# A change to a kernel

A Trainium2 kernel in raw Bass. Each change is traced through the code before it is run; then its result is given, and at the end why.

## The inputs

From the reference program:

~~~python
kernel_name = 'mk_vit_tower_d1_tok_img768_r4_f1c994'
~~~

The reference program's inputs, by name, type and shape:

~~~text
x: float32 [64, 3, 96, 96]
L0_tok_W: float32 [192, 768]
L0_tok_b: float32 [192]
L0_tok_pos_emb: float32 [36, 192]
L0_attn_A_log: float32 [192, 16]
L0_attn_D_param: float32 [192]
L0_attn_W_bc: float32 [192, 32]
L0_attn_W_dt: float32 [192, 48]
L0_attn_W_dtp: float32 [48, 192]
L0_attn_b_dt: float32 [192]
L0_attn_rms_scale: float32 [192]
L0_ffn_Wg: float32 [192, 4]
L0_ffn_bg: float32 [4]
L0_ffn_Wge: float32 [4, 192, 8]
L0_ffn_bge: float32 [4, 8]
L0_ffn_W1: float32 [32, 192, 768]
L0_ffn_b1: float32 [32, 768]
L0_ffn_W2: float32 [32, 768, 192]
L0_ffn_b2: float32 [32, 192]
~~~

## The kernel

This version passes the check below. Parts that the changes do not touch are left out, as marked.

~~~python
from contextlib import ExitStack
import concourse.bass as bass
from concourse import mybir
F32 = mybir.dt.float32
F32R = mybir.dt.float32r
BF16 = mybir.dt.bfloat16
I32 = mybir.dt.int32
ACT = mybir.ActivationFunctionType
ALU = mybir.AluOpType
AX_X = mybir.AxisListType.X
LN2 = 0.6931471805599453
BATCH, CH, IMG, PATCH = 64, 3, 96, 16
HP = IMG // PATCH
WP = IMG // PATCH
SEQ = HP * WP
D = 192
# ... lines 17 to 20 left out
Q = 4
QB = BATCH // Q
QT = QB * SEQ
HT = QT // 2
TP = QB * HP
NCH = FLAT // 128
DB = D // 64
UC = 8
PAD = SEQ + 1
GROUPS, PER = 4, 8
NE = GROUPS * PER
M = 768
MC = M // 128
NR = GROUPS + NE
ROWW = D + NE
# ... lines 36 to 41 left out
MID = 2
DUPS = (("l", 0), ("l", 1), ("u", 0), ("u", 1), ("l", 2), ("u", 2))
WRING = 4
def tower(nc, t, out):
    ctx = ExitStack()
    with ctx:
# ... lines 48 to 51 left out
        rows_dram = nc.dram_tensor("rows_dram", (TOK + BLK, ROWW), F32, kind="Internal").ap()
        acc_dram = nc.dram_tensor("acc_dram", (TOK + BLK, D), F32, kind="Internal").ap()
        ps = ctx.enter_context(nc.psum_tensor("ps", [128, 8, 512], F32))
        ident = sb("ident", [128, 128])
        zero = sb("zero", [128, ROWW])
        iota = sb("iota", [128, 128])
        iota_p = sb("iota_p", [128, 1])
        tok_id = sb("tok_id", [TP, Q * WP])
        pad_id = sb("pad_id", [128, 1])
        carry = sb("carry", [128, NE])
        maskf = sb("maskf", [TP, Q * WP, NE])
        rank = sb("rank", [TP, Q * WP, NE])
# ... lines 64 to 85 left out
        b2 = sb("b2", [NE, D])
# ... lines 87 to 102 left out
        fs = sb("fs", [TP, WP, D])
        hs = sb("hs", [TP, WP, D])
# ... lines 105 to 132 left out
        h2 = hs
        row = sb("row", [TP, WP, ROWW])
# ... lines 135 to 146 left out
        grk = sb("grk", [TP, 2, WP, GROUPS])
        erk = spare(1536, 384).rearrange("p (a w e) -> p a w e", a=2, e=PER)
        gsel = sb("gsel", [TP, WP, GROUPS])
        esel = spare(1920, 192).rearrange("p (w e) -> p w e", e=PER)
        gz = sb("gz", [TP, WP])
        ez = sb("ez", [TP, WP * GROUPS])
        fac = sb("fac", [TP, WP, GROUPS])
        mask = sb("mask", [TP, WP + 1, NE], BF16)
        combt = xt[0:NE, 0]
        names = ("passed", "set_dve", "const_in", "pad_set", "made", "copied", "turned", "x_loaded", "x_split", "patch_t", "patch_c", "emb",
# ... lines 157 to 163 stand in the diff
        block = early.enter_context(nc.Block())
        NCONST = 19
        last_q = Q - 1
        NMADE = 24
        U = DB * UC
        ROUTE = 26
        HTS = HT // SEQ
        def tokens(ap, b=2):
            return ap.rearrange("p (s c) -> p s c", c=PAD)[:, :, 1:PAD]
        def by_block(x):
            return x[:].rearrange("p g (k c) -> p (g k) c", k=DB)
        def y_out(act, q, k):
            act.wait_ge(s["unit_y"], q * U + (k + 1) * UC)
            act.activation(yt[:, k, :].rearrange("p (b n) -> p b n", b=2), ps[0:64, 0:2, 0:HT], ACT.Copy)\
                .then_inc(s["y_c"], 1)
        def turn_tokens(pe, src, done="xn_t"):
            for g in range(WP):
                for kc, p in ((0, 128), (1, 64)):
                    last = pe.transpose(ps[0:p, 2 * kc + g // 3, (g % 3) * TP:(g % 3 + 1) * TP],
                                        src[:, g, 128 * kc:128 * kc + p], ident[0:TP, 0:TP])
            last.then_inc(s[done], 1)
        @block.sync
        def _(sp):
            n = [0]
            def load(dst, src):
                sp.dma_start(dst, src).then_inc(s["const_in"], 16)
                n[0] += 1
            img = t["x"].rearrange("(q b) c (h p) w -> q b h c (p w)", q=Q, h=HP)
# ... lines 192 to 208 left out
            load(b2[:], t["L0_ffn_b2"])
            sp.wait_ge(s["made"], 4)
            load(wdtp[0:RANK, :], t["L0_attn_W_dtp"])
            load(wdtp[64:65, :], t["L0_attn_b_dt"].rearrange("(a d) -> a d", a=1))
            assert n[0] == NCONST, n
            sp.dma_start(rows_dram[TOK:TOK + BLK, :], zero[:]).then_inc(s["pad_set"], 16)
            sp.dma_start(acc_dram[TOK:TOK + BLK, :], zero[:, 0:D]).then_inc(s["pad_set"], 16)
            def images(q):
                for c in range(CH):
                    src = img[q] if isinstance(q, int) else img[bass.ds(q, 1)].rearrange("a b h c n -> (a b) h c n")
                    sp.dma_start(x_in[:, c, :], src[:, :, c, :]).then_inc(s["x_loaded"], 16)
            def results(q):
# ... lines 221 to 233 stand in the diff
            images(1)
            with sp.Fori(0, last_q) as q:
                with sp.If(q < Q - 2):
                    sp.wait_ge(s["x_split"], (q + 2) * CH)
                    sp.sem_inc(s["passed"], 1)
# ... lines 239 to 244 stand in the diff
            def made(ins):
                n[0] += 1
                ins.then_inc(s["made"], 1)
                pool.wait_ge(s["made"], n[0])
            def cut(ap, pattern, base, mult, op=ALU.is_ge, fill=0.0):
                made(pool.affine_select(out=ap, in_=ap, compare_op=op, fill=fill, base=base,
                                        pattern=pattern, channel_multiplier=mult))
            made(pool.memset(zero[:], 0.0))
            made(pool.memset(zt[32:64, :], 0.0))
            made(pool.memset(zt[64:65, :], 1.0))
            made(pool.memset(wdtp[:], 0.0))
            made(pool.memset(ident[:], 0.0))
            cut(ident[:], [[-1, 128]], 0, 1, ALU.not_equal, 1.0)
# ... lines 258 to 274 left out
            cut(upper4[:], [[-1, GROUPS], [1, GROUPS]], -1, 0)
            pool.iota(rank_i[:], [[1, PER]], 0, 0, allow_small_or_imprecise_dtypes=True)
            pool.iota(iota[:], [[1, 128]], 0, 0, allow_small_or_imprecise_dtypes=True)
            pool.iota(iota_p[:], [[0, 1]], 0, 1, allow_small_or_imprecise_dtypes=True)
            pool.iota(pad_id[:], [[0, 1]], TOK + 1, 1, allow_small_or_imprecise_dtypes=True)
            pool.iota(tok_id[:], [[QT, Q], [1, WP]], 1, WP, allow_small_or_imprecise_dtypes=True)
            pool.memset(at[:], 0.0)
            pool.memset(wt[:], 0.0)
            pool.memset(dt_[:], 0.0)
# ... lines 284 to 296 stand in the diff
                def add_shifted(i):
                    pool.wait_ge(s["unit_w"], q * U + i + 1)
                    if i >= 2:
                        pool.wait_ge(s["unit_s"], q * U + i - 1)
                    pool.tensor_tensor(dt_[:, i % 2, 1:], wt[:, i % 2, 1:], wt[:, i % 2, :-1], ALU.add)\
                        .then_inc(s["unit_d"], 1)
                for i in range(U):
                    add_shifted(i)
                    if with_front:
# ... lines 306 to 312 stand in the diff
                units(q, True)
            units(last_q, False)
        @block.scalar
        def _(act):
            for j in range(NCH):
                act.wait_ge(s["turned"], j + 1)
                act.activation(w_t[:, j, :], ps[:, j % 4, 0:D], ACT.Copy).then_inc(s["copied"], 1)
            act.wait_ge(s["turned"], NCH + 1)
            act.wait_ge(s["set_dve"], 1)
            act.activation(abias[:], ps[:, 7, 0:UC * DB], ACT.Identity, bias=cols[:, 0:1], scale=-0.5)\
                .then_inc(s["copied"], 1)
            def split(q):
                act.wait_ge(s["x_loaded"], (q + 1) * 16 * CH)
                if not isinstance(q, int) or q >= 1:
                    act.wait_ge(s["emb"], q * WP)
                act.sem_inc(s["passed"], 1)
                for c in range(CH):
                    act.activation(x_p[:, :, c * PATCH * PATCH:(c + 1) * PATCH * PATCH].rearrange("r g (p v) -> r p g v", p=PATCH),
                                   x_in[:, c, :].rearrange("r (p g v) -> r p g v", p=PATCH, g=WP), ACT.Copy)\
                        .then_inc(s["x_split"], 1)
            def dup_hi(q, i):
                which, k = DUPS[i]
                act.wait_ge(s["dup_pe"], q * 6 + i + 1)
                act.activation({"l": rd, "u": ru}[which][:, k, :].rearrange("p (r b g) -> p b g r", b=2, g=3),
                               ps[:, MID:MID + 2, 0:HT].rearrange("p b (g r) -> p b g r", g=3), ACT.Copy)\
                    .then_inc(s["dup_hi"], 1)
            def front(q, i):
                if i < WP:
                    act.wait_ge(s["patch_t"], q * WP + i + 1)
                    act.activation(xt[:, i % 2].rearrange("p (b j) n -> p b (j n)", b=2), ps[:, MID:MID + 2, 0:HT], ACT.Copy)\
                        .then_inc(s["patch_c"], 1)
                if i == 6:
                    act.wait_ge(s["ln"], q * 3 + 2)
                    act.activation(sd[:], mv[:, :, 1], ACT.Sqrt, bias=cols[0:TP, 1:2]).then_inc(s["ln_act"], 1)
                if i in (9, 10):
                    kc, p = ((0, 128), (1, 64))[i - 9]
                    act.wait_ge(s["xn_t"], q * 2 + kc + 1)
                    act.activation(xnt[0:p, kc, :].rearrange("p (r b g) -> p b g r", b=2, g=3),
                                   ps[0:p, MID:MID + 2, 0:HT].rearrange("p b (g r) -> p b g r", g=3), ACT.Copy)\
                        .then_inc(s["xn_c"], 1)
                if i in (11, 12):
                    j = i - 11
                    act.wait_ge(s["rep_pe"], q * 2 + j + 1)
                    act.activation((next_b, next_c)[j][:].rearrange("p (b n) -> p b n", b=2), ps[:, MID:MID + 2, 0:HT], ACT.Copy)\
                        .then_inc(s["rep_act"], 1)
                if i == 13:
                    act.wait_ge(s["z_pe"], q + 1)
                    act.activation(zt[0:RANK].rearrange("p (b n) -> p b n", b=2), ps[0:RANK, MID:MID + 2, 0:HT], ACT.Copy)\
                        .then_inc(s["z_act"], 1)
                if i in (14, 15):
                    part = dl[:, 0:4, :] if i == 14 else dl[:, 4:6, :]
                    act.wait_ge(s["dt_pe"], q * 2 + i - 13)
                    act.activation(part.rearrange("p (b g) d -> p b (g d)", g=2),
                                   ps[0:TP, MID:MID + (2 if i == 14 else 1), 0:2 * D], ACT.Copy).then_inc(s["soft_act"], 1)
# ... lines 367 to 371 left out
                if i == 16:
                    act.wait_ge(s["soft_act"], q * 5 + 4)
                    act.activation(lg[:], ex[:], ACT.Ln, bias=1.0).then_inc(s["soft_act"], 1)
                if i == 17:
# ... lines 376 to 380 left out
                    act.activation(rs2[:], ss[:], ACT.Sqrt, scale=1.0 / D, bias=cols[0:TP, 2:3]).then_inc(s["rms_act"], 1)
                if i == 18:
                    act.wait_ge(s["rms_dve"], q * 2 + 2)
                    act.activation(th[:], w1m[:], ACT.Tanh, scale=1.0 / HALF, bias=cols[0:TP, 3:4]).then_inc(s["gate_act"], 1)
                if i == 19:
                    act.wait_ge(s["gate_act"], q * 3 + 1)
                    act.activation(two_l[:], by_block(th).unsqueeze(2).to_broadcast(twice), ACT.Ln,
                                   scale=HALF, bias=cen[0:TP, :]).then_inc(s["gate_act"], 1)
                    act.activation(sq[:], th[:], ACT.Sqrt, scale=HALF, bias=cen[0:TP, :]).then_inc(s["gate_act"], 1)
                if i == 20:
                    dup_hi(q, 0)
                if i == 21:
                    dup_hi(q, 1)
                    act.wait_ge(s["u_done"], q + 1)
                    act.activation(two_u[:], by_block(ex).unsqueeze(2).to_broadcast(twice), ACT.Copy).then_inc(s["two"], 1)
                if i == 22:
                    dup_hi(q, 2)
                if i == 23:
                    dup_hi(q, 3)
            def behind(q):
                dup_hi(q, 4)
                act.wait_ge(s["rep_act"], q * 2 + 2)
                if not isinstance(q, int):
                    act.wait_ge(s["unit_c"], q * U)
                act.activation(brep[:], next_b[:], ACT.Copy).then_inc(s["set_rep"], 1)
# ... lines 406 to 413 stand in the diff
                        decay(q, i + 1)
                    if i % UC == 1 and i > UC:
# ... lines 416 to 424 stand in the diff
                    act.wait_ge(s["unit_s"], q * U + i - 1)
                act.activation(tokens(at[:, i % 2]).rearrange("p (b s) c -> p b s c", b=2),
                               ps[:, 4:6, 0:HT].rearrange("p b (s c) -> p b s c", c=SEQ), ACT.Tanh,
                               scale=-0.5, bias=abias[:, i:i + 1]).then_inc(s["unit_a"], 1)
            def back(q):
                act.wait_ge(s["ln2"], q * 3 + 2)
                act.activation(sd[:], mv[:, :, 1], ACT.Sqrt, bias=cols[0:TP, 1:2]).then_inc(s["ln2_act"], 1)
                act.wait_ge(s["x2_t"], q + 1)
                for kc, p in ((0, 128), (1, 64)):
                    last = act.activation(xnt[0:p, kc, :].rearrange("p (b n) -> p b n", b=2),
                                          ps[0:p, 2 * kc:2 * kc + 2, 0:HT], ACT.Copy)
                last.then_inc(s["x2_c"], 1)
# ... lines 437 to 463 stand in the diff
            pe.wait_ge(s["made"], NMADE)
            for j in range(NCH):
                if j >= 4:
                    pe.wait_ge(s["copied"], j - 3)
                for a in range(2):
                    last = pe.transpose(ps[:, j % 4, a * 96:a * 96 + 96], w_in[:, a, j * 128:(j + 1) * 128], ident[0:96, 0:96])
                last.then_inc(s["turned"], 1)
            pe.transpose(ps[:, 7, 0:UC * DB], alog[:], ident[0:UC * DB, 0:UC * DB]).then_inc(s["turned"], 1)
            pe.wait_ge(s["copied"], NCH + 1)
            pe.wait_ge(s["set_dve"], 5)
            def dup(q, i):
                which, k = DUPS[i]
                if i == 0:
# ... lines 477 to 479 left out
                    pe.sem_inc(s["passed"], 1)
                if i == 2:
                    pe.wait_ge(s["two"], q + 1)
                if i > 0:
                    pe.wait_ge(s["dup_lo"], q * 6 + i)
                for g in range(WP):
                    last = pe.transpose(ps[:, MID + g // 3, (g % 3) * TP:(g % 3 + 1) * TP],
                                        {"l": two_l, "u": two_u}[which][:, g * DB + k].rearrange("p a c -> p (a c)"), ident[0:TP, 0:TP])
                last.then_inc(s["dup_pe"], 1)
            def embed(q, g):
                pe.wait_ge(s["patch_c"], q * WP + g + 1)
                for j in range(NCH):
                    last = pe.matmul(ps[0:TP, MID, 0:D], xt[:, g % 2, j, :], w_t[:, j, :], start=(j == 0), stop=(j == NCH - 1))
                last.then_inc(s["emb"], 1)
# ... lines 494 to 500 stand in the diff
                        last = pe.transpose(ps[:, MID + j // 3, (j % 3) * TP:(j % 3 + 1) * TP],
                                            x_p[:, i, j * 128:(j + 1) * 128], ident[0:TP, 0:TP])
                    last.then_inc(s["patch_t"], 1)
                if i == 8:
                    pe.wait_ge(s["xn_done"], q + 1)
                    pe.matmul(ps[0:TP, MID, 0:D], shift[:], xn[:, WP - 1, :], start=True, stop=True, skip_group_check=True)\
                        .then_inc(s["shifted"], 1)
                if i in (9, 10):
                    kc, p = ((0, 128), (1, 64))[i - 9]
# ... lines 510 to 513 left out
                    pe.sem_inc(s["passed"], 1)
                    for g in range(WP):
                        last = pe.transpose(ps[0:p, MID + g // 3, (g % 3) * TP:(g % 3 + 1) * TP],
                                            xn[:, g, 128 * kc:128 * kc + p], ident[0:TP, 0:TP])
                    last.then_inc(s["xn_t"], 1)
                if i in (11, 12):
# ... lines 520 to 524 left out
                    for b in range(2):
                        for kc, p in ((0, 128), (1, 64)):
                            last = pe.matmul(ps[:, MID + b, 0:HT], wrep[0:p, kc, j].rearrange("p a n -> p (a n)"),
                                             xnt[0:p, kc, b * HT:(b + 1) * HT], start=(kc == 0), stop=(kc == 1))
                    last.then_inc(s["rep_pe"], 1)
                if i == 13:
                    pe.wait_ge(s["rep_act"], q * 2 + 2)
                    for b in range(2):
                        for kc, p in ((0, 128), (1, 64)):
                            last = pe.matmul(ps[0:RANK, MID + b, 0:HT], wdt[0:p, kc, :], xnt[0:p, kc, b * HT:(b + 1) * HT],
                                             start=(kc == 0), stop=(kc == 1))
                    last.then_inc(s["z_pe"], 1)
                if i in (14, 15):
# ... lines 538 to 541 left out
                    for g in (range(0, 4) if i == 14 else range(4, WP)):
                        last = pe.matmul(ps[0:TP, MID + g % 4 // 2, (g % 2) * D:(g % 2 + 1) * D],
                                         zt[:].rearrange("p (r g) -> p g r", g=WP)[:, g, :], wdtp[:], start=True, stop=True)
                    last.then_inc(s["dt_pe"], 1)
                if i == 15:
                    for g in range(WP):
                        for kc, p in ((0, 128), (1, 64)):
                            last = pe.matmul(ps[0:TP, MID + 1, g * 32:g * 32 + 32],
# ... lines 550 to 554 left out
            def behind(q):
                dup(q, 4)
                dup(q, 5)
            def units(q, with_front):
                def spread(i):
                    k, c = divmod(i, UC)
                    for src, bank, free, done in ((ru, 6, "unit_w", "unit_ru"), (rd, 4, "unit_a", "unit_rd")):
                        if i >= 1:
                            pe.wait_ge(s[free], q * U + i)
                        for b in range(2):
                            last = pe.matmul(ps[:, bank + b, 0:HT], sel[:, c, :], src[:, k, b * HT:(b + 1) * HT], start=True, stop=True)
                        last.then_inc(s[done], 1)
                def gather_y(i):
                    k, c = divmod(i, UC)
                    pe.wait_ge(s["unit_c"], q * U + i + 1)
                    if c == 0 and k >= 1:
                        pe.wait_ge(s["y_c"], q * DB + k)
                    for b in range(2):
                        last = pe.matmul(ps[0:64, b, 0:HT], red[:, c, :], cs[:, i % 3, b * HT:(b + 1) * HT],
                                         start=(c == 0), stop=(c == UC - 1), skip_group_check=True)
                    last.then_inc(s["unit_y"], 1)
                pe.wait_ge(s["dup_lo"], (q + 1) * 6)
                spread(0)
                for i in range(U):
                    if i + 1 < U:
                        spread(i + 1)
                    if with_front:
                        front(q + 1, i)
                    if i >= 2:
# ... lines 584 to 593 stand in the diff
                pe.wait_ge(s["unit_a"], (q + 1) * U)
                pe.sem_inc(s["passed"], 1)
                for g in range(WP):
                    for k in range(DB):
# ... lines 598 to 603 stand in the diff
                turn_tokens(pe, row, "x2_t")
                pe.wait_ge(s["x2_c"], q + 1)
                for g in range(WP):
                    for kc, p in ((0, 128), (1, 64)):
                        last = pe.matmul(ps[0:TP, 7, g * NR:(g + 1) * NR], xnt[0:p, kc, g * TP:(g + 1) * TP], wrt[0:p, kc, :],
                                         start=(kc == 0), stop=(kc == 1), skip_group_check=True)
                last.then_inc(s["log_pe"], 1)
                pe.wait_ge(s["route"], q * ROUTE + ROUTE - 2)
                pe.matmul(ps[:, 2, 0:(WP + 1) * NE], tri[:], mask[:].rearrange("p g e -> p (g e)"), start=True, stop=False,
                          skip_group_check=True)
                for g in range(WP):
                    last = pe.matmul(ps[:, 2, (g + 1) * NE:(WP + 1) * NE], ones[:],
# ... lines 616 to 631 stand in the diff
                    embed(0, i)
            behind(0)
            with pe.Fori(0, last_q) as q:
                units(q, True)
# ... lines 636 to 641 stand in the diff
            def setup(ins):
                n[0] += 1
                ins.then_inc(s["set_dve"], 1)
            dve.memset(cols[:, 0:1], 0.5 * LN2)
            dve.memset(cols[:, 1:2], 1e-5)
            dve.memset(cols[:, 2:3], 1e-6)
            dve.memset(cen[:], CEN)
            setup(dve.memset(cols[:, 3:4], -CEN / HALF))
            dve.wait_ge(s["made"], NMADE)
            dve.wait_ge(s["const_in"], 16 * (NCONST))
# ... lines 652 to 656 left out
            setup(dve.tensor_tensor(pos[:].rearrange("p (g d) -> p g d", d=D), pos[:].rearrange("p (g d) -> p g d", d=D),
                                    b_in[:].unsqueeze(1).to_broadcast([TP, WP, D]), ALU.add))
            dve.wait_ge(s["set_dve"], 4)
            setup(dve.memset(cs[:, :, 0:1], 0.0))
            def moments(q, src, steps):
# ... lines 662 to 665 left out
                dve.sem_inc(s["passed"], 1)
# ... lines 667 to 676 left out
            def dup_lo(q, i):
                which, k = DUPS[i]
                dve.wait_ge(s["dup_hi"], q * 6 + i + 1)
                part = {"l": rd, "u": ru}[which][64:128, k, :].rearrange("p (r b g) -> p b g r", b=2, g=3)
                dve.tensor_tensor(part, ps[64:128, MID:MID + 2, 0:HT].rearrange("p b (g r) -> p b g r", g=3), part.bitcast(F32),
                                  ALU.subtract).then_inc(s["dup_lo"], 1)
            def front(q, i):
                if i < WP:
                    dve.wait_ge(s["emb"], q * WP + i + 1)
                    dve.tensor_tensor(h[:, i, :], ps[0:TP, MID, 0:D], pos[:, i * D:(i + 1) * D], ALU.add).then_inc(s["emb_sum"], 1)
# ... lines 687 to 691 left out
                if i == 8:
                    dve.wait_ge(s["xn_done"], q + 1)
                    dve.tensor_tensor(xs[:, 1:, :], xn[:, 1:, :], xn[:, :-1, :], ALU.add)
                    dve.wait_ge(s["shifted"], q + 1)
                    dve.tensor_tensor(xs[:, 0, :], ps[0:TP, MID, 0:D], xn[:, 0, :], ALU.add).then_inc(s["xs_done"], 1)
                if i == 16:
                    dve.wait_ge(s["soft_act"], q * 5 + 4)
                    dve.tensor_scalar(w1m[:], ex[:], 1.0, -1.0, ALU.add, ALU.add).then_inc(s["soft"], 1)
                    dve.wait_ge(s["soft"], q * 2 + 1)
                    dve.tensor_tensor(ab[:], w1m[:], ex[:], ALU.subtract).then_inc(s["soft"], 1)
                if i == 15:
                    dve.wait_ge(s["bc_pe"], q + 1)
                    dve.tensor_copy(bc[:], ps[0:TP, MID + 1, 0:WP * 32].rearrange("p (g n) -> p g n", g=WP)).then_inc(s["bc_dve"], 1)
# ... lines 705 to 707 left out
                    dve.tensor_reduce(cb[:], bcp[:], AX_X, ALU.add).then_inc(s["bc_dve"], 1)
                if i == 17:
                    dve.wait_ge(s["soft_act"], q * 5 + 5)
                    dve.scalar_tensor_tensor(out=dl[:], in0=dl[:], scalar=0.0, in1=lg[:], op0=ALU.max, op1=ALU.add)\
# ... lines 712 to 723 left out
                if i == 20:
                    dup_lo(q, 0)
# ... lines 726 to 729 left out
                if i == 21:
                    dup_lo(q, 1)
                if i == 22:
                    dup_lo(q, 2)
                    dve.wait_ge(s["u_done"], q + 1)
                    dve.wait_ge(s["skip_pool"], q * 2 + 2)
                    dve.sem_inc(s["passed"], 1)
                    for g in range(WP):
                        last = dve.scalar_tensor_tensor(out=fs[:, g, :], in0=ex[:, g, :], scalar=cb[:, g:g + 1], in1=fs[:, g, :],
                                                        op0=ALU.mult, op1=ALU.add)
                    last.then_inc(s["skip"], 1)
                if i == 23:
                    dup_lo(q, 3)
            def behind(q):
                dup_lo(q, 4)
                dup_lo(q, 5)
            def units(q, with_front):
                def inputs(i):
                    dve.wait_ge(s["unit_ru"], q * U + i + 1)
                    if i >= 2:
                        dve.wait_ge(s["unit_d"], q * U + i - 1)
                    dve.tensor_tensor(tokens(wt[:, i % 2]).rearrange("p (b s) c -> p b s c", b=2),
                                      ps[:, 6:8, 0:HT].rearrange("p b (s c) -> p b s c", c=SEQ),
                                      brep[:].rearrange("p (b s c) -> p b s c", b=2, c=SEQ), ALU.mult).then_inc(s["unit_w"], 1)
                def outputs(i):
                    dve.wait_ge(s["unit_s"], q * U + i + 1)
                    if i >= 3:
                        dve.wait_ge(s["unit_y"], q * U + i - 2)
                    dve.tensor_tensor(cs[:, i % 3, :].rearrange("p (s c) -> p s c", c=SEQ), tokens(s_t[:, i % 2]),
                                      crep[:].rearrange("p (s c) -> p s c", c=SEQ), ALU.mult).then_inc(s["unit_c"], 1)
                dve.wait_ge(s["set_rep"], (q + 1) * 2)
                inputs(0)
                for i in range(U):
                    if i + 1 < U:
                        inputs(i + 1)
                    if i >= 1:
                        outputs(i - 1)
                    dve.wait_ge(s["unit_d"], q * U + i + 1)
                    dve.wait_ge(s["unit_a"], q * U + i + 1)
                    dve.tensor_tensor_scan(s_t[:, i % 2, :], dt_[:, i % 2, :], at[:, i % 2, :], 0.0, ALU.add, ALU.mult)\
# ... lines 770 to 779 stand in the diff
                pair = "p (g d) -> p g d"
# ... lines 781 to 788 stand in the diff
                    m[0] += 1
                    ins.then_inc(s["route"], 1)
                    dve.wait_ge(s["route"], q * ROUTE + m[0])
                WG = WP * GROUPS
                dve.wait_ge(s["log_pe"], q + 1)
                logits = ps[0:TP, 7, 0:WP * NR].rearrange("p (g n) -> p g n", g=WP)
                link(dve.tensor_tensor(gl[:], logits[:, :, 0:GROUPS], rbias[:, 0:GROUPS].unsqueeze(1).to_broadcast([TP, WP, GROUPS]), ALU.add))
                link(dve.tensor_tensor(el[:].rearrange("p (w g) e -> p w (g e)", g=GROUPS), logits[:, :, GROUPS:NR],
                                       rbias[:, GROUPS:NR].unsqueeze(1).to_broadcast([TP, WP, NE]), ALU.add))
# ... lines 798 to 801 left out
                for x, cmp, up, rk, selx, w, n_ in ((gl, gcmp[:], upper4, grk, gsel, WP, GROUPS), (el, ecmp, upper, erk, esel, WG, PER)):
                    big = [TP, w, n_, n_]
                    link(dve.tensor_tensor(cmp, x[:].unsqueeze(2).to_broadcast(big), x[:].unsqueeze(3).to_broadcast(big), ALU.is_gt))
                    link(dve.tensor_tensor(cmp.rearrange("p w i j -> p w (i j)"), cmp.rearrange("p w i j -> p w (i j)"),
                                           up[:].rearrange("p i j -> p (i j)").unsqueeze(1).to_broadcast([TP, w, n_ * n_]), ALU.mult))
                    dve.tensor_reduce(rk[:, 0], cmp, AX_X, ALU.add)
                    link(dve.tensor_reduce(rk[:, 1], cmp.rearrange("p w i j -> p w j i"), AX_X, ALU.add))
                    link(dve.tensor_tensor(rk[:, 0], rk[:, 0], rk[:, 1], ALU.subtract))
                    link(dve.tensor_tensor(rk[:, 0], rk[:, 0], rank_i[:, 0:n_].unsqueeze(1).to_broadcast([TP, w, n_]), ALU.add))
                    link(dve.tensor_scalar(selx[:], rk[:, 0], 2.0, None, ALU.is_lt))
                dve.wait_ge(s["route_act"], q + 1)
                dve.tensor_tensor(gp[:], gp[:], gsel[:], ALU.mult)
                link(dve.tensor_tensor(ep[:], ep[:], esel[:], ALU.mult))
                dve.tensor_reduce(gz[:], gp[:], AX_X, ALU.add)
                link(dve.tensor_reduce(ez[:], ep[:], AX_X, ALU.add))
# ... lines 817 to 821 left out
                chosen = maskf[:, bass.ds(q * WP, WP), :]
                dve.tensor_tensor(row[:, :, D:ROWW].rearrange("p w (g e) -> p w g e", g=GROUPS), ep[:].rearrange("p (w g) e -> p w g e", g=GROUPS),
                                  fac[:].unsqueeze(3).to_broadcast([TP, WP, GROUPS, PER]), ALU.mult)
                dve.tensor_tensor(chosen.rearrange("p w (g e) -> p (w g) e", g=GROUPS), esel[:],
                                  gsel[:].rearrange("p w g -> p (w g)").unsqueeze(2).to_broadcast([TP, WG, PER]), ALU.mult)
                link(dve.tensor_tensor(mask[:, 0:WP, :].rearrange("p w (g e) -> p (w g) e", g=GROUPS), esel[:],
                                       gsel[:].rearrange("p w g -> p (w g)").unsqueeze(2).to_broadcast([TP, WG, PER]), ALU.mult))
                assert m[0] == ROUTE - 2, m
                dve.wait_ge(s["cnt_pe"], q + 1)
# ... lines 831 to 851 stand in the diff
        NG = Q * WP
        cnt_i = lb("cnt_i", [128, NE], I32)
        nblk_i = lb("nblk_i", [128, NE], I32)
        nblk = lb("nblk", [128, NE])
        endb = lb("endb", [128, NE])
        first = lb("first", [128, NE])
        key = lb("key", [TP, NG, NE])
        top = lb("top", [TP, NG, 8])
        slot_i = lb("slot_i", [TP, NG, TOPK], I32)
# ... lines 861 to 864 left out
        passed_e = lb("passed_e", [128, NE])
# ... lines 866 to 868 left out
        end_tab = lb("end_tab", [1, NE], I32)
# ... lines 870 to 873 left out
        xg = lb("xg", [128, SETR, ROWW])
# ... lines 875 to 881 left out
        for n_ in ("tab", "oh", "oh_used", "e_t", "ready", "gathered0", "gathered1", "gathered2", "gathered3", "col",
                   "added", "x_t", "x_e", "h_pe", "h_act", "y_pe", "y_dve",
                   "w_in0", "w_in1", "w_in2", "w_in3", "w_ready", "out_done", "b1_one"):
            s[n_] = sem("p2_" + n_)
# ... lines 886 to 890 left out
        def _(sp):
            def load_expert(e, j):
                one = (lambda ap: ap[e]) if isinstance(e, int) else (lambda ap: ap[bass.ds(e, 1)][0])
                w1, w2_, b1 = one(t["L0_ffn_W1"]), one(t["L0_ffn_W2"]), one(t["L0_ffn_b1"])
                sp.dma_start(w1a[:, j, :], w1[0:128, :]).then_inc(w_in_[j], 16)
                sp.dma_start(w1b[0:64, j, :], w1[128:D, :]).then_inc(w_in_[j], 16)
                sp.dma_start(w1b[64:65, j, :], b1.rearrange("(a m) -> a m", a=1)).then_inc(w_in_[j], 16)
                sp.dma_start(w2[:, j, :, :], w2_.rearrange("(c p) d -> p c d", p=128)).then_inc(w_in_[j], 16)
            for e in range(WRING):
                load_expert(e, e)
                if e >= 1:
                    sp.wait_ge(w_in_[e - 1], 64)
                    sp.sem_inc(s["w_ready"], 1)
            sp.wait_ge(s["ready"], 1)
            with sp.Fori(1, NE // WRING) as r:
                for j in range(WRING):
                    end = sp.value_load(end_tab[0:1, bass.ds((r - 1) * WRING + j, 1)], min_val=1, max_val=NBLK)
                    sp.wait_ge(s["y_pe"], end)
                    load_expert(r * WRING + j, j)
                    sp.wait_ge(w_in_[(j - 1) % WRING], 64 * r if j == 0 else 64 * (r + 1))
                    sp.sem_inc(s["w_ready"], 1)
            sp.wait_ge(w_in_[WRING - 1], 64 * (NE // WRING))
            sp.sem_inc(s["w_ready"], 1)
            sp.wait_ge(s["added"], 16 * NBLK)
            sp.dma_start(out.rearrange("b s d -> (b s) d"), acc_dram[0:TOK, :]).then_inc(s["out_done"], 16)
            sp.wait_ge(s["out_done"], 16)
        @block2.gpsimd
        def _(pool):
            def column(ring, t_, j):
                pool.tensor_copy(ring[:, j:j + 1], ix[:, bass.ds(t_, 1)]).then_inc(s["col"], 1)
            def gather(t_, j, cols):
                column(ixg, t_, j)
                pool.wait_ge(s["col"], cols)
                pool.sem_inc(s["passed"], 1)
# ... lines 925 to 929 left out
            with pool.Fori(0, NBLK // SETR) as r:
                for j in range(SETR):
# ... lines 932 to 936 left out
                    pool.sem_inc(s["passed"], 1)
                    pool.indirect_dma_start(acc_dram, bass.IndirectOffsetOnAxis(ixs[:, j:j + 1], 0), ys[:, j % 2, :], None,
                                            compute_op=ALU.add).then_inc(s["added"], 16)
                    gather(r * SETR + j + SETR, j, (r * SETR + j + 1) * 2 + SETR)
                pool.wait_ge(s["added"], (r + 1) * SETR * 16)
                pool.sem_inc(s["passed"], 1)
# ... lines 943 to 952 left out
        def _(act):
            act.wait_ge(s["b1_one"], 1)
            def x_out(t_, j):
# ... lines 956 to 958 left out
                act.activation(xa[:, j, :], ps[:, 5 * j, 0:BLK], ACT.Copy)
                act.activation(xb[0:64, j, :], ps[0:64, 5 * j, BLK:2 * BLK], ACT.Copy).then_inc(s["x_e"], 1)
# ... lines 961 to 975 left out
        def _(pe):
            pe.wait_ge(s["e_t"], 1)
            pe.transpose(ps[0:1, 1, 0:128], e_col[:], ident[:]).then_inc(s["e_t"], 1)
# ... lines 979 to 985 left out
            def turn_x(t_, j):
# ... lines 987 to 992 left out
                pe.sem_inc(s["passed"], 1)
                pe.transpose(ps[:, 5 * (j % 2), 0:BLK], xg[:, j, 0:128], ident[:])
                pe.transpose(ps[0:64, 5 * (j % 2), BLK:2 * BLK], xg[:, j, 128:D], ident[:]).then_inc(s["x_t"], 1)
# ... lines 996 to 1006 left out
            def at_place(place, layer, b, x):
                with pe.If(place < 2):
                    with pe.If(place < 1):
# ... lines 1010 to 1012 left out
                with pe.Else():
                    with pe.If(place < 3):
# ... lines 1015 to 1018 left out
            def step(t_, j):
# ... lines 1020 to 1022 left out
                if not fixed or t_ < NBLK:
                    e = pe.value_load(e_tab[0:1, bass.ds(t_, 1)], min_val=0, max_val=NE - 1)
# ... lines 1025 to 1030 left out
                    pe.sem_inc(s["passed"], 1)
# ... lines 1032 to 1034 left out
                if not fixed or t_ >= 1:
# ... lines 1036 to 1042 left out
                    pe.sem_inc(s["passed"], 1)
# ... lines 1044 to 1046 left out
        def _(dve):
# ... lines 1048 to 1053 left out
            link(dve.tensor_scalar(cnt_i[:], carry[:], float(BLK - 1), None, ALU.add))
# ... lines 1055 to 1057 left out
            link(dve.tensor_tensor_scan(endb[:], nblk[:], zero[:, 0:NE], 0.0, ALU.add, ALU.add))
            link(dve.tensor_tensor(first[:], endb[:], nblk[:], ALU.subtract))
            link(dve.tensor_scalar(first[:], first[:], float(BLK), 1.0, ALU.mult, ALU.add))
            link(dve.tensor_scalar(passed_e[:], endb[:], iota_p[:, 0:1], None, ALU.is_le))
            link(dve.tensor_reduce(e_col[:], passed_e[:], AX_X, ALU.add))
            dve.tensor_scalar(e_col[:], e_col[:], float(NE - 1), None, ALU.min).then_inc(s["e_t"], 1)
            dve.tensor_copy(end_tab[:], endb[0:1, :])
            link(dve.tensor_tensor(key[:], rank[:], first[0:TP].unsqueeze(1).to_broadcast([TP, NG, NE]), ALU.add))
# ... lines 1066 to 1069 left out
            link(dve.tensor_scalar(slot_i[:], top[:, :, 0:TOPK], -1.0, None, ALU.add))
# ... lines 1071 to 1087 left out
            dve.tensor_scalar(ix[:, NBLK:], zero[:, 0:SETR], 0.0, pad_id[:, 0:1], ALU.mult, ALU.add)
            link(dve.scalar_tensor_tensor(out=empty[:], in0=ps[:, 0, 0:NBLK], scalar=-1.0, in1=empty[:], op0=ALU.add, op1=ALU.add))
            link(dve.tensor_scalar(ix[:, NBLK:], zero[:, 0:SETR], pad_id[:, 0:1], -1.0, ALU.add, ALU.add))
            dve.tensor_copy(ix[:, 0:NBLK], empty[:]).then_inc(s["ready"], 1)
            def step(t_, j):
                fixed = isinstance(t_, int)
                if not fixed or t_ >= 1:
                    e = dve.value_load(e_tab[0:1, bass.ds(t_ - 1, 1)], min_val=0, max_val=NE - 1)
# ... lines 1096 to 1119 left out
~~~

## The check

Each version is built for the chip and then run in the instruction-level simulator with its race detector on. The run must end, and the outputs must be finite and agree with the reference within bounds. A version can fail by a data race, a semaphore race, a deadlock, NaN or inf, wrong values, a read of memory that it has not written, or a refusal by the build. The simulator fills memory that was never written with NaN and refuses most reads of bytes that still belong to an earlier tile.

## Change 1, to the kernel above

~~~diff
--- before.py
+++ after.py
@@ -157,7 +157,7 @@
                  "emb_sum", "ln", "ln_act", "xn_done", "shifted", "xs_done", "xn_t", "xn_c", "rep_pe", "rep_act", "set_rep",
                  "z_pe", "z_act", "bc_pe", "bc_dve", "dt_pe", "soft_act", "soft", "dl_done", "rms_act",
                  "rms_dve", "gate_act", "u_done", "two", "dup_pe", "dup_hi", "dup_lo", "unit_rd", "unit_ru", "unit_a",
-                 "unit_w", "unit_d", "unit_s", "unit_c", "unit_y", "y_c", "y_t", "skip_pool", "skip", "set_next", "res",
+                 "unit_w", "unit_d", "unit_s", "unit_c", "unit_y", "y_c", "y_t", "skip_pool", "skip", "set_next", "res", "bias_a", "b2_a", "b2_b",
                  "ln2", "ln2_act", "x2_done", "x2_t", "x2_c", "log_pe", "route", "route_act", "cnt_pe",
                  "comb_t", "comb_c", "b2_pe", "stored", "quarter_done")
         s = {n: sem(n) for n in names}
@@ -221,13 +221,9 @@
                 sp.wait_ge(s["route"], (q + 1) * ROUTE)
                 sp.dma_start(rows_dram[bass.ds(q * QT, QT), :].rearrange("(p g) c -> p g c", p=TP), row[:])\
                     .then_inc(s["stored"], 16)
-                sp.wait_ge(s["res"], (q + 1) * 6)
+                sp.wait_ge(s["res"], (q + 1) * 4)
                 sp.dma_start(acc_dram[bass.ds(q * QT, QT), :].rearrange("(p g) c -> p g c", p=TP), h2[:])\
                     .then_inc(s["stored"], 16)
-                sp.wait_ge(s["stored"], (q + 1) * 32)
-                sp.sem_inc(s["quarter_done"], 1)
-                sp.wait_ge(s["quarter_done"], (q + 1) * 5)
-                sp.sem_inc(s["passed"], 1)
             sp.wait_ge(s["turned"], NCH)
             images(0)
             sp.wait_ge(s["x_split"], CH)
@@ -239,6 +235,8 @@
                     images((q + 2) & (Q - 1))
                 results(q)
             results(last_q)
+            sp.wait_ge(s["stored"], 32 * Q)
+            sp.sem_inc(s["passed"], 1)
         @block.gpsimd
         def _(pool):
             n = [0]
@@ -284,13 +282,13 @@
             made(pool.memset(carry[:], 0.0))
             assert n[0] == NMADE, n
             def front(q, i):
-                if i == 10:
+                if i == 14:
                     pool.wait_ge(s["xn_done"], q + 1)
                     if not isinstance(q, int):
                         pool.wait_ge(s["set_next"], q)
                     pool.tensor_tensor(fs[:], xn[:], dpar[:].unsqueeze(1).to_broadcast([TP, WP, D]), ALU.mult)\
                         .then_inc(s["skip_pool"], 1)
-                if i == 11:
+                if i == 15:
                     pool.wait_ge(s["skip_pool"], q * 2 + 1)
                     pool.tensor_tensor(fs[:], fs[:], h[:], ALU.add).then_inc(s["skip_pool"], 1)
             def units(q, with_front):
@@ -306,7 +304,7 @@
                         front(q + 1, i)
                 pool.wait_ge(s["unit_d"], (q + 1) * U)
                 pool.sem_inc(s["quarter_done"], 1)
-                pool.wait_ge(s["quarter_done"], (q + 1) * 5)
+                pool.wait_ge(s["quarter_done"], (q + 1) * 4)
             for i in range(U):
                 front(0, i)
             with pool.Fori(0, last_q) as q:
@@ -406,8 +404,6 @@
                 act.activation(crep[:], next_c[:], ACT.Copy).then_inc(s["set_rep"], 1)
                 dup_hi(q, 5)
             def units(q, with_front):
-                act.wait_ge(s["skip"], q + 1)
-                act.activation(hs[:], fs[:], ACT.Copy).then_inc(s["set_next"], 1)
                 decay(q, 0)
                 for i in range(U):
                     if i + 1 < U:
@@ -416,9 +412,22 @@
                         y_out(act, q, i // UC - 1)
                     if with_front:
                         front(q + 1, i)
+                    if i == 6:
+                        with act.If(q > 0):
+                            weights_out(q - 1)
+                    if i == 12:
+                        with act.If(q > 0):
+                            act.wait_ge(s["stored"], q * 32)
+                            act.sem_inc(s["passed"], 1)
+                        act.wait_ge(s["skip"], q + 1)
+                        act.activation(hs[:], fs[:], ACT.Copy).then_inc(s["set_next"], 1)
                 y_out(act, q, DB - 1)
                 if with_front:
                     behind(q + 1)
+            def weights_out(q):
+                act.wait_ge(s["comb_t"], q + 1)
+                act.activation(combt[:].rearrange("e (b g) r -> e b (g r)", b=2), ps[0:NE, MID:MID + 2, 0:HT], ACT.Copy)\
+                    .then_inc(s["comb_c"], 1)
             def decay(q, i):
                 act.wait_ge(s["unit_rd"], q * U + i + 1)
                 if i >= 2:
@@ -437,27 +446,25 @@
                 act.wait_ge(s["route"], q * ROUTE + 6)
                 act.activation(gp[:], gs[:], ACT.Exp)
                 act.activation(ep[:], es[:], ACT.Exp).then_inc(s["route_act"], 1)
-                act.wait_ge(s["comb_t"], q + 1)
-                act.activation(combt[:].rearrange("e (b g) r -> e b (g r)", b=2), ps[0:NE, 0:2, 0:HT], ACT.Copy)\
-                    .then_inc(s["comb_c"], 1)
-                act.wait_ge(s["comb_c"], q + 1)
+                act.wait_ge(s["route_act"], q + 1)
                 act.sem_inc(s["quarter_done"], 1)
             twice = [TP, WP * DB, 2, 64]
             split(0)
-            for i in range(WP):
+            for i in range(U):
                 front(0, i)
-            split(1)
-            for i in range(WP, U):
-                front(0, i)
+                if i == 16:
+                    split(1)
             behind(0)
             with act.Fori(0, last_q) as q:
                 units(q, True)
                 with act.If(q < Q - 2):
                     split(q + 2)
                 back(q)
-                act.wait_ge(s["quarter_done"], (q + 1) * 5)
+                act.wait_ge(s["quarter_done"], (q + 1) * 4)
             units(last_q, False)
             back(last_q)
+            act.wait_ge(s["quarter_done"], Q * 4)
+            weights_out(last_q)
         @block.tensor
         def _(pe):
             pe.wait_ge(s["const_in"], 16 * (NCONST))
@@ -494,7 +501,7 @@
             def front(q, i):
                 if i == 0:
                     pe.wait_ge(s["x_split"], (q + 1) * CH)
-                if 1 <= i < WP:
+                if 1 <= i <= WP:
                     pe.wait_ge(s["emb_sum"], q * WP + i)
                 if i < WP:
                     for j in range(NCH):
@@ -584,10 +591,25 @@
                         gather_y(i - 2)
                     if with_front and i < WP:
                         embed(q + 1, i)
+                    if 6 <= i <= 8:
+                        with pe.If(q > 0):
+                            bias(q - 1, i - 6)
                 gather_y(U - 2)
                 gather_y(U - 1)
-                if with_front:
-                    behind(q + 1)
+            def bias(q, part):
+                if part == 0:
+                    for g in range(WP):
+                        last = pe.transpose(ps[0:NE, MID + g // 3, (g % 3) * TP:(g % 3 + 1) * TP], row[:, g, D:ROWW], ident[0:TP, 0:TP])
+                    last.then_inc(s["comb_t"], 1)
+                else:
+                    if part == 1:
+                        pe.wait_ge(s["comb_c"], q + 1)
+                    else:
+                        pe.wait_ge(s["bias_a"], q + 1)
+                    for g in (range(0, 4) if part == 1 else range(4, WP)):
+                        bank = MID + g // 2 if part == 1 else MID + 1
+                        last = pe.matmul(ps[0:TP, bank, (g % 2) * D:(g % 2 + 1) * D], combt[:, g, :], b2[:], start=True, stop=True)
+                    last.then_inc(s[("b2_a", "b2_b")[part - 1]], 1)
             def back(q, with_front):
                 pe.wait_ge(s["y_c"], (q + 1) * DB)
                 pe.wait_ge(s["unit_w"], (q + 1) * U)
@@ -598,6 +620,8 @@
                         last = pe.transpose(ps[0:TP, 4 + g // 2, (g % 2) * D + 64 * k:(g % 2) * D + 64 * k + 64],
                                             yt[:, k, :].rearrange("p (r g) -> p g r", g=WP)[:, g, :], ident[0:64, 0:64])
                 last.then_inc(s["y_t"], 1)
+                if with_front:
+                    behind(q + 1)
                 pe.wait_ge(s["x2_done"], q + 1)
                 if with_front:
                     pe.wait_ge(s["dup_lo"], (q + 2) * 6)
@@ -616,16 +640,9 @@
                                      mask[:, g, :].unsqueeze(1).to_broadcast([TP, WP - g, NE]), start=False, stop=(g == WP - 1),
                                      skip_group_check=True)
                 last.then_inc(s["cnt_pe"], 1)
-                for g in range(WP):
-                    last = pe.transpose(ps[0:NE, g // 3, (g % 3) * TP:(g % 3 + 1) * TP], row[:, g, D:ROWW], ident[0:TP, 0:TP])
-                last.then_inc(s["comb_t"], 1)
-                pe.wait_ge(s["comb_c"], q + 1)
-                for g in range(WP):
-                    last = pe.matmul(ps[0:TP, 4 + g // 2, (g % 2) * D:(g % 2 + 1) * D], combt[:, g, :], b2[:], start=True, stop=True)
-                last.then_inc(s["b2_pe"], 1)
-                pe.wait_ge(s["b2_pe"], q + 1)
+                pe.wait_ge(s["cnt_pe"], q + 1)
                 pe.sem_inc(s["quarter_done"], 1)
-                pe.wait_ge(s["quarter_done"], (q + 1) * 5)
+                pe.wait_ge(s["quarter_done"], (q + 1) * 4)
             for i in range(U):
                 front(0, i)
                 if i < WP:
@@ -636,6 +653,8 @@
                 back(q, True)
             units(last_q, False)
             back(last_q, False)
+            for part in range(3):
+                bias(last_q, part)
         @block.vector
         def _(dve):
             n = [0]
@@ -770,10 +789,16 @@
                         .then_inc(s["unit_s"], 1)
                     if with_front:
                         front(q + 1, i)
+                    if i in (7, 8):
+                        with dve.If(q > 0):
+                            bias(q - 1, i - 7)
                 outputs(U - 1)
-                if with_front:
-                    behind(q + 1)
-            def back(q):
+            def bias(q, part):
+                dve.wait_ge(s[("b2_a", "b2_b")[part]], q + 1)
+                g, b, n_ = ((0, MID, 2), (4, MID + 1, 1))[part]
+                mine = h2[:, g:g + 2 * n_, :].rearrange("p (b g) d -> p b (g d)", g=2)
+                dve.tensor_tensor(mine, ps[0:TP, b:b + n_, 0:2 * D], mine, ALU.add).then_inc(s[("bias_a", "res")[part]], 1)
+            def back(q, with_front):
                 dve.wait_ge(s["set_next"], q + 1)
                 dve.wait_ge(s["y_t"], q + 1)
                 dve.sem_inc(s["passed"], 1)
@@ -781,8 +806,12 @@
                 for j in range(3):
                     dve.tensor_tensor(h2[:, 2 * j:2 * j + 2, :], ps[0:TP, 4 + j, 0:2 * D].rearrange(pair, g=2),
                                       h2[:, 2 * j:2 * j + 2, :], ALU.add).then_inc(s["res"], 1)
-                dve.wait_ge(s["res"], q * 6 + 3)
+                if with_front:
+                    dup_lo(q + 1, 4)
+                dve.wait_ge(s["res"], q * 4 + 3)
                 moments(q, h2, "ln2")
+                if with_front:
+                    dup_lo(q + 1, 5)
                 norm(q, h2, row, "ln2", "ln2_act", "x2_done")
                 m = [0]
                 def link(ins):
@@ -831,21 +860,18 @@
                 link(dve.tensor_tensor(rank[:, bass.ds(q * WP, WP), :], ps[0:TP, 2, 0:WP * NE].rearrange("p (w e) -> p w e", w=WP),
                                        carry[0:TP].unsqueeze(1).to_broadcast([TP, WP, NE]), ALU.add))
                 link(dve.tensor_tensor(carry[:], carry[:], ps[:, 2, WP * NE:(WP + 1) * NE], ALU.add))
-                dve.wait_ge(s["b2_pe"], q + 1)
-                for j in range(3):
-                    dve.tensor_tensor(h2[:, 2 * j:2 * j + 2, :], h2[:, 2 * j:2 * j + 2, :],
-                                      ps[0:TP, 4 + j, 0:2 * D].rearrange(pair, g=2), ALU.add).then_inc(s["res"], 1)
-                dve.wait_ge(s["res"], (q + 1) * 6)
                 dve.sem_inc(s["quarter_done"], 1)
-                dve.wait_ge(s["quarter_done"], (q + 1) * 5)
+                dve.wait_ge(s["quarter_done"], (q + 1) * 4)
             for i in range(U):
                 front(0, i)
             behind(0)
             with dve.Fori(0, last_q) as q:
                 units(q, True)
-                back(q)
+                back(q, True)
             units(last_q, False)
-            back(last_q)
+            back(last_q, False)
+            for part in range(2):
+                bias(last_q, part)
         early.close()
         def lb(name, shape, dt=F32):
             return ctx.enter_context(nc.sbuf_tensor(name, shape, dt))
~~~

### Trace

1. The hunks in order.
 - Names: `bias_a`, `b2_a`, `b2_b` are added.
 - SP `results`: `res` threshold goes from 6 to 4 per quarter, and the `stored` and `quarter_done` waits go. A final `stored >= 32*Q` is added.
 - Pool: the `fs` steps move from i=10, 11 to 14, 15. The barrier counts 4.
 - Act: `hs` copy moves to i=12, behind `stored >= q*32`. `weights_out(q-1)` is at i=6 and reads banks 2, 3 into `combt`. `split(1)` moves to i=16. The barrier counts 4, and a tail is added.
 - PE: `front` waits `emb_sum` at i=6 too. `bias(q-1, 0..2)` runs at i=6, 7, 8 in banks 2, 3. `behind(q+1)` moves into `back`, and the old bias block goes.
 - DVE: `bias(q-1, 0..1)` runs at i=7, 8. `dup_lo` 4 and 5 move into `back`. The old `res` additions and their waits go, and a tail is added.

2. Barrier. Pool, Act, PE and DVE each still have one `sem_inc(s["quarter_done"], 1)` per quarter. The values are 4, 8, 12, 16, matching `(q + 1) * 4`, and every participant has its own increment before its own wait.

3. Does the store of `row` or `hs` overlap the next overwrite, now that SP left the barrier? For q=1, `act.wait_ge(s["stored"], q * 32)` asks for 32, both DMAs of quarter 0. The rows DMA of quarter 1 needs `route` 52, which comes after DVE's `set_next >= 2`, which comes after that wait, so no newer DMA can fill the count. DVE rewrites `row` only after `set_next`. `hs` and `row` are both covered.

4. `res`: three increments in `back` plus one in bias part 1 give 4. The part 0 addition signals only `bias_a`. PE part 2 waits `bias_a`, and DVE part 1 waits `b2_b`, so the fourth `res` implies that part 0 landed. The acc DMA therefore reads finished `hs`.

5. Can SP starve Act? `images(q+2)` is issued in trip q before `results(q)`, and needs `results(q-1)` to end, which needs `res = 4q`, reached at DVE i=8 of `units(q)`. Act's `split(q+2)` comes after `units(q)`. For q=1, `images(3)` follows res 4, and split(3) then has its data. No cycle.

6. Pool and `fs`. Act reads `fs` at i=12 for quarter q and then raises `set_next` to q+1. Pool `front(q+1, 14)` waits `set_next >= q+1`. DVE's i=22 waits both pool increments. Ordered.

7. `behind(q+1)` in `back`. PE transposes y into banks 4 to 6, then dup 4 into banks 2, 3. Act's `dup_hi(4)` needs only that. DVE does `dup_lo(4)` after the res additions, PE does dup 5, Act does dup_hi 5, and DVE does `dup_lo(5)` after the moments. Act's `back` sqrt follows. PE waits `dup_lo (q+2)*6` before the x2 transposes use banks 0 to 3. No circular wait appears.

8. Bias chain, trip q=1. PE i=6: `front` waits `emb_sum` 2*6+6 = 18, so DVE has drained the last embed from bank 2. The transposes of `row` fill banks 2, 3 and `comb_t` becomes 1. Act i=6 copies to `combt` (`xt[0:NE, 0]`). Its last reader, embed 4, precedes `comb_t` on PE, whose matmuls complete in order. PE i=7 waits `comb_c >= 1` and writes g=0..3: g=0, 1 to bank 2, g=2, 3 to bank 3, columns 0:384. `b2_a` becomes 1. DVE i=7 waits it and reads banks 2 and 3, then raises `bias_a`.

9. Does anything keep PE off bank 2 until that read ends? PE i=8 runs `spread(9)`, then `front(2, 8)`: `pe.wait_ge(s["xn_done"], q + 1)` followed by `pe.matmul(ps[0:TP, MID, 0:D], shift[:], ...)`. That overwrites bank 2 columns 0:192, the g=0 bias sum. `bias(0, 2)`, which holds the `bias_a` wait, comes after `front`, so it does not protect this write.

10. Other waits before the shift matmul. `spread(9)` waits `unit_w >= 24+9` and `unit_a >= 33`. The ninth `unit_w` is `inputs(8)`, issued at the top of DVE i=7, before `front` and `bias`. The ninth `unit_a` is `decay(8)` at Act i=7, depending on `unit_rd` and scan 6. `gather_y(5)` waits `unit_c` for `outputs(5)`, from DVE i=6. None follows the bias read.

11. What of `xn_done`? It is raised by DVE's norm, whose call lies in left-out lines 687 to 691. The printed i=8 block begins by waiting for it, so the norm is earlier in DVE order. If it is in `front(…, 6)` or `(…, 7)`, it precedes `bias(q-1, 0)`, since the loop calls `front(q + 1, i)` before `if i in (7, 8)`. Only a norm hidden at i=8 would order the read first. Act's Sqrt at i=6 fits a norm at 7, but those lines are not printed.

12. On that placement, DVE signals `xn_done`, then starts reading banks 2 and 3, while PE may already run the shift matmul into bank 2, partitions 0 to TP. The Trainium skill's PSUM page says a TensorE write and a VectorE read in one bank and quadrant at once raise a collision and give wrong data, and nothing stalls them. This is an unordered write after read.

13. DVE i=8 reads bank 2 for `xs` and then bank 3 for part 1. PE part 2 writes bank 3 only after `bias_a`. Bank 3 is safe.

14. Tails. After `quarter_done` 16, DVE has read rank and carry from bank 2. PE, Act and DVE then follow the same chain with no `front`, so no shift matmul interferes. `units(last_q)` passes a plain int to `If(q > 0)`. How the builder treats it is not shown, so nothing is rested on it.

15. Weighing. Waits, counts, stores and the deadlock paths hold. The one open access is the shift matmul into bank 2 at PE i=8, against DVE's part 0 read of that bank. The printed waits do not order them, unless the unseen norm call sits after that read. The forecast is a data race in the first trip with q > 0.

Verdict before the run: it fails with a data race (chance of passing: 27 in 100).

### Result

The version failed with a data race.

~~~text
PsumBankConflict: PSUM bank conflict (core 0): PE WRITE(ps) and the earlier DVE READ(ps) both use PSUM bank 2, partitions 0-31, and nothing orders them: the earlier instruction is DVE instruction #297 and engine PE is only synchronized with DVE instructions through #296.
Prior Instruction I-2299 : DVE TensorTensor wait:S[b2_a]>=R[DVE_DVE___fori_2139_i_snap_2142] out=[dt.float32@hs_set:[[1152, 96], [1, 768]]] in=[dt.float32@ps_set+1024:[[4096, 96], [512, 2], [1, 384]], dt.float32@hs_set:[[1152, 96], [1, 768]]] op=AluOpType.add  update:S[bias_a]++1
Current Instruction I-1350 :  PE Matmult wait:S[xn_done]>=R[PE_tmp_1147] out=[dt.float32@ps_set+1024:[[4096, 96], [1, 192]]] in=[dt.float32@xn_set+960:[[1152, 96], [1, 192]], dt.float32@shift_set:[[96, 96], [1, 96]]] start_tensor_calc=True stop_tensor_calc=True tile_size=(128, 128) tile_position=(0, 0)  update:S[shifted]++1
~~~

## Trying a fix

Steps 9 to 12 found this: PE's `xn_done` matmul writes bank 2 while DVE #297, raising `bias_a`, is unordered; PE knows only #296. PE must wait `bias_a` before `front` at i=8. Likely the same slip at i=9: bank 3 needs `res`, raised by part 1.

~~~diff
--- before.py
+++ after.py
@@ -587,4 +587,8 @@
                         spread(i + 1)
                     if with_front:
+                        if i in (8, 9):
+                            with pe.If(q > 0):
+                                pe.wait_ge(s[("bias_a", "res")[i - 8]], (q, q * 4)[i - 8])
+                                pe.sem_inc(s["passed"], 1)
                         front(q + 1, i)
                     if i >= 2:
~~~

In trip q, `bias_a` reaches q and `res` reaches 4q when DVE has finished both bank reads, so the shift matmul and the i=9 transposes come after them. DVE needs only `b2_a` and `b2_b`, which PE raises before each new wait, so no cycle forms. The next increments of both counts follow these waits. The left-out lines and the moved `fs` and `split` steps may hide a second fault. Chance of passing: 80 in 100.

The patched version passed the check.

The run bears out step 12: with both waits in, no race is reported and the run ends; the version was not run on a chip. The patch cures the fault. The `res` wait was not tested alone, and its need rests on left-out lines 510 to 513, so it is not proven. The patch gives up overlap: PE holds the shift matmul until DVE's part 0 addition ends, and at i=9 the transposes into both banks until its part 1 addition ends, though part 1 reads only bank 3. DVE's part 1 also stands behind the other waits of its i=8 slot, `shifted` among them; PE raises `shifted` before its `res` wait, so that adds no cycle.

## Why change 1 failed

The deciding rule comes from the Trainium skill's PSUM page: a TensorE write and a VectorE read in one bank and quadrant must not overlap. A chip raises a collision and may return wrong data, so it would be harmed when they meet. Before the change, the bias used banks 4 to 6 in `back`, and DVE joined the `quarter_done` barrier after reading them.

The trace in hindsight. The forecast before the run was right, by the right cause. Steps 9, 10 and 12 decided it. Step 13 goes too far in "Bank 3 is safe". It looked only at the part 2 write. `front(q + 1, 9)` also transposes into `MID + g // 3`, banks 2 and 3, and of the vector instructions `spread(10)` waits directly only for `inputs(9)`, issued before DVE part 1. Lines of that front block are left out, so this second race is likely, and no run showed it; the patched version has the `res` wait against it. Step 15 repeats the slip when it calls the shift matmul "the one open access".

Step 11 rested on the unprinted norm call; the message's "through #296" settles that `xn_done` comes before the read. The patched version keeps `units(last_q, False)` and passes, which settles step 14's doubt about a plain int in `If`.

To carry over. When work is moved into PSUM banks that an interleaved pipeline shares, find for every later access by another engine to the same bank and quadrant, in later slots too, a wait, direct or through a chain of waits, that puts it after the earlier access.
